# A change to a kernel

A Trainium2 kernel in raw Bass. Each change is traced through the code before it is run; then its result is given, and at the end why.

## The inputs

From the reference program:

~~~python
kernel_name = 'mk_adaln_ffn_d1_seqx_r8_919c57'
~~~

The reference program's inputs, by name, type and shape:

~~~text
x: float32 [16, 128, 128]
fside_Bx1x1024x16_0: float32 [16, 1, 128, 16]
cond_1024: float32 [16, 128]
L0_cond_W: float32 [128, 128]
L0_cond_fc_bias: float32 [128]
L0_ffn_gate_w: float32 [16, 128]
L0_ffn_up_w: float32 [16, 512, 128]
L0_ffn_up_b: float32 [16, 512]
L0_ffn_gw: float32 [16, 512, 128]
L0_ffn_gb: float32 [16, 512]
L0_ffn_down_w: float32 [16, 128, 512]
L0_ffn_down_b: float32 [16, 128]
L0_ffn_sh_gate_w: float32 [256, 128]
L0_ffn_sh_up_w: float32 [256, 128]
L0_ffn_sh_down_w: float32 [128, 256]
~~~

## The kernel

This version passes the check below.

~~~python
from contextlib import ExitStack
import concourse.bass as bass
from concourse import mybir
ALU = mybir.AluOpType
ACT = mybir.ActivationFunctionType
AX_X = mybir.AxisListType.X
F32 = mybir.dt.float32
BF16 = mybir.dt.bfloat16
I32 = mybir.dt.int32
F32R = mybir.dt.float32r
P = 128
B = 16
T = B * P
R = 16
E = 16
CAP = T * 2 // E
CT = CAP // P
F = 512
FC = F // P
SH = 256
SC = SH // P
K = P // E
CH = T // K
HB = CH // P
ROW = P + E
UPPER = [4.0 ** (6 - n) for n in range(7)]
LOWER = [4.0 ** (7 - n) for n in range(8)]
STEPS = len(UPPER) + len(LOWER)
C_WT, C_COND, C_FCB = 0, 128, 144
C_FIRST = C_FCB + 1
C_GATE, C_ID, C_J, C_UNIT = C_FIRST, C_FIRST + 240, C_FIRST + 368, C_FIRST + 370
C_NEXT = C_UNIT + 3 * STEPS
C_N = C_NEXT + 3 * STEPS
WARM = 8
IN_STEPS, OUT_STEPS = range(0, 14), range(2, STEPS)
LOWER_STEPS = range(3, 7)
SLOTS = B - len(OUT_STEPS)
GATE_AT = P - E
B_ONES, B_HALF, B_LOW, B_IOTA = 0, P, 2 * P, 3 * P
B_BLK = B_IOTA + P * B
B_NEG = B_BLK + E * B
B_N = B_NEG + E * B
S_G, S_U, S_D = 0, SH, 2 * SH
S_N = 3 * SH
G_G, G_U, G_GB, G_UB = 0, F, 2 * F, 2 * F + FC
G_N = 2 * F + 2 * FC
def moe_program(nc, xT, fsT, cf, cb, shw, wgu, wd, down_b, out):
    ctx = ExitStack()
    with ctx:
        def sb(name, shape, dt=F32):
            return ctx.enter_context(nc.sbuf_tensor(name, shape, dt))
        def sem(name):
            return ctx.enter_context(nc.semaphore(name))
        table = nc.dram_tensor("h_and_scores", (T, ROW), F32, kind="Internal").ap()
        xT_sb = sb("xT_sb", [P, B, P])
        fsT_sb = sb("fsT_sb", [R, B, P])
        cf_sb = sb("cf_sb", [P, C_N])
        cb_sb = sb("cb_sb", [P, B_N], BF16)
        sh_sb = sb("sh_sb", [P, S_N])
        db_sb = sb("db_sb", [P, E, P])
        wgu_sb = [sb(f"wgu{i}", [P, G_N]) for i in range(4)]
        wd_sb = [sb(f"wd{i}", [P, FC, P]) for i in range(2)]
        biasT = sb("biasT", [P, B])
        weff = sb("weff", [P, B, P])
        hT = sb("hT", [P, T])
        hrow = sb("hrow", [P, B, ROW])
        score = sb("score", [P, CH])
        cand = sb("cand", [P, 3])
        place = sb("place", [P, 1])
        coarse_at = sb("coarse_at", [P, 1])
        place4 = sb("place4", [P, 1])
        passed = sb("passed", [P, 3])
        coarse = sb("coarse", [P, CH], mybir.dt.uint16)
        fine = sb("fine", [P, CH], mybir.dt.uint16)
        higher = sb("higher", [P, CH], BF16)
        same = sb("same", [P, CH], BF16)
        signs = sb("signs", [P, CH])
        hits = sb("hits", [P, 2, CH], BF16)
        cnt = sb("cnt", [P, 4], BF16)
        warm = sb("warm", [P, P], BF16)
        spare = sb("spare", [P, 2])
        rank_cnt = sb("rank_cnt", [P, 3], BF16)
        above = sb("above", [P, CH])
        equal = sb("equal", [P, CH])
        zeros = sb("zeros", [P, CH])
        ranks = sb("ranks", [P, 2, CH])
        slot = sb("slot", [P, CH])
        second = sb("second", [P, E, B])
        row_of = sb("row_of", [P, E, B], BF16)
        parts = sb("parts", [P, CT, 4, E, B], BF16)
        sh_silu = [sb(f"sh_silu{i}", [P, SH]) for i in range(2)]
        sh_up = [sb(f"sh_up{i}", [P, SH]) for i in range(2)]
        sh_act = [sb(f"sh_act{i}", [P, SH]) for i in range(2)]
        first = sb("first", [P, B, P])
        onehot = [sb(f"onehot{i}", [P, P, B], BF16) for i in range(2)]
        parts_of = [sb(f"parts_of{i}", [P, CT * 4, B], BF16) for i in range(2)]
        idx_g = [sb(f"idx_g{i}", [P, CT], I32) for i in range(4)]
        idx_s = [sb(f"idx_s{i}", [P, CT], I32) for i in range(2)]
        rows = [sb(f"rows{i}", [P, CT, ROW]) for i in range(4)]
        weight = [sb(f"weight{i}", [P, CT]) for i in range(4)]
        x_hi = [sb(f"x_hi{i}", [P, CAP], F32R) for i in range(2)]
        x_lo = [sb(f"x_lo{i}", [P, CAP], F32R) for i in range(2)]
        w_hi = [sb(f"w_hi{i}", [P, 2 * F], F32R) for i in range(2)]
        w_lo = [sb(f"w_lo{i}", [P, 2 * F], F32R) for i in range(2)]
        silu = sb("silu", [P, FC, CAP])
        act_sb = [sb(f"act{i}", [P, FC, CAP]) for i in range(2)]
        y_raw = sb("y_raw", [P, CT, P])
        y_sb = [sb(f"y{i}", [P, CT, P]) for i in range(2)]
        down_banks = ctx.enter_context(nc.psum_tensor("down_banks", [P, CT, 512], F32))
        bank = [None if i in (1, 2) else ctx.enter_context(nc.psum_tensor(f"bank{i}", [P, 512], F32))
                for i in range(8)]
        bank[1:3] = down_banks[:, 0, :], down_banks[:, 1, :]
        WT = cf_sb[:, C_WT:C_WT + P]
        ident = cf_sb[:, C_ID:C_ID + P]
        token, token_neg = cf_sb[:, C_J:C_J + 1], cf_sb[:, C_J + 1:C_J + 2]
        ones = cb_sb[:, B_ONES:B_ONES + P]
        half = cb_sb[:, B_HALF:B_HALF + P]
        halves = score[:].bitcast(mybir.dt.uint16).rearrange("p (c two) -> p c two", two=2)
        lower = cb_sb[:, B_LOW:B_LOW + P]
        iota = cb_sb[:, B_IOTA:B_IOTA + P * B].rearrange("p (m b) -> p m b", b=B)
        block_neg = cb_sb[:, B_NEG:B_NEG + E * B].rearrange("p (e b) -> p e b", e=E)
        block_at = cb_sb[:, B_BLK:B_BLK + E * B].rearrange("p (e b) -> p e b", b=B)
        ld_fs, ld_wt, ld_cf, ld_cb, warm_ready = (
            sem("ld_fs"), sem("ld_wt"), sem("ld_cf"), sem("ld_cb"), sem("warm_ready"))
        ld_x = [sem(f"ld_x{g}") for g in range(4)]
        ld_sh, ld_db = sem("ld_sh"), sem("ld_db")
        ld_wgu = [sem(f"ld_wgu{i}") for i in range(4)]
        ld_wd = [sem(f"ld_wd{i}") for i in range(2)]
        bias_ready, lowrank_ready, weff_ready = sem("bias_ready"), sem("lowrank_ready"), sem("weff_ready")
        y_ready, h_ready, hrow_T, hrow_ready = sem("y_ready"), sem("h_ready"), sem("hrow_T"), sem("hrow_ready")
        logits_ready, score_ready, scoreT, hscore_ready = (
            sem("logits_ready"), sem("score_ready"), sem("scoreT"), sem("hscore_ready"))
        counted, counted_act, summed, cand_ready, fine_ready, coarse_ready, higher_ready = (
            sem("counted"), sem("counted_act"), sem("summed"), sem("cand_ready"), sem("fine_ready"),
            sem("coarse_ready"), sem("higher_ready"))
        sh_gu, sh_up_ready, sh_act_ready, sh_down, first_ready = (
            sem("sh_gu"), sem("sh_up_ready"), sem("sh_act_ready"), sem("sh_down"), sem("first_ready"))
        rank_counted, offs_ready, slot_ready, slotT, chain = (
            sem("rank_counted"), sem("offs_ready"), sem("slot_ready"), sem("slotT"), sem("chain"))
        parts_ready, pool_turn, second_ready = sem("parts_ready"), sem("pool_turn"), sem("second_ready")
        act_turn = sem("act_turn")
        table_done = [sem(f"table_done{i}") for i in range(2)]
        first_done = [sem(f"first_done{i}") for i in range(2)]
        onehot_ready, idx_summed, idx_ready = sem("onehot_ready"), sem("idx_summed"), sem("idx_ready")
        gathered = [sem(f"gathered{i}") for i in range(4)]
        idx_kept, parts_of_ready = sem("idx_kept"), sem("parts_of_ready")
        scattered = [sem(f"scattered{i}") for i in range(2)]
        xin_T, x_hi_ready, x_lo_ready = sem("xin_T"), sem("x_hi_ready"), sem("x_lo_ready")
        w_hi_ready, w_lo_ready = sem("w_hi_ready"), sem("w_lo_ready")
        gu_ready, silu_ready, act_ready = sem("gu_ready"), sem("silu_ready"), sem("act_ready")
        down_ready, y_read, y_done = sem("down_ready"), sem("y_read"), sem("y_done")
        def loads(s, e, slots=2):
            return e // slots * s + s
        UNROLL = 4
        TURNS = (E - 4) // UNROLL
        sh_bank = [bank[1], bank[7]]
        def shared_behind(n, finish, start):
            if n in IN_STEPS:
                start(IN_STEPS.index(n))
            if n in OUT_STEPS:
                finish(OUT_STEPS.index(n))
        def shared_slot(n, finish, start):
            if len(OUT_STEPS) + n < B:
                finish(len(OUT_STEPS) + n)
            if len(IN_STEPS) + n < B:
                start(len(IN_STEPS) + n)
        block = ctx.enter_context(nc.Block())
        @block.sync
        def _(sp):
            sp.dma_start(fsT_sb[:], fsT).then_inc(ld_fs, 16)
            for g in range(4):
                sp.dma_start(xT_sb[:, 4 * g:4 * g + 4, :], xT[:, 4 * g:4 * g + 4, :]).then_inc(ld_x[g], 16)
            sp.dma_start(cf_sb[:, C_FIRST:], cf[:, C_FIRST:]).then_inc(ld_cf, 16)
            sp.dma_start(cb_sb[:], cb).then_inc(ld_cb, 16)
            sp.dma_start(sh_sb[:], shw).then_inc(ld_sh, 16)
            for e in range(2):
                sp.dma_start(wgu_sb[e][:], wgu[e]).then_inc(ld_wgu[e], 16)
                sp.dma_start(wd_sb[e][:], wd[e]).then_inc(ld_wd[e], 16)
            for e in range(2, 4):
                sp.dma_start(wgu_sb[e][:], wgu[e]).then_inc(ld_wgu[e], 16)
            sp.dma_start(db_sb[:], down_b.partition_broadcast(P)).then_inc(ld_db, 16)
            sp.wait_ge(hrow_ready, 4)
            sp.wait_ge(hscore_ready, 1)
            trows = table.rearrange("(b p) c -> p b c", p=P)
            for n in range(2):
                sp.dma_start(trows[:, 8 * n:8 * n + 8, :], hrow[:, 8 * n:8 * n + 8, :]).then_inc(table_done[n], 16)
            orows = out.rearrange("b p c -> p b c")
            for n in range(2):
                sp.wait_ge(first_ready, 8 * n + 8)
                sp.dma_start(orows[:, 8 * n:8 * n + 8, :], first[:, 8 * n:8 * n + 8, :]).then_inc(first_done[n], 16)
            def load_gu(e, p):
                sp.wait_ge(act_ready, e * FC - 3 * FC)
                sp.dma_start(wgu_sb[p][:], wgu[bass.ds(e, 1)].rearrange("o p c -> (o p) c")).then_inc(ld_wgu[p], 16)
            def load_d(e, p):
                sp.wait_ge(down_ready, e - 1)
                sp.dma_start(wd_sb[p][:], wd[bass.ds(e, 1)].rearrange("o p c d -> (o p) c d")).then_inc(ld_wd[p], 16)
            with sp.Fori(0, TURNS) as i:
                for u in range(UNROLL):
                    load_gu(i * UNROLL + (4 + u), u)
                    load_d(i * UNROLL + (2 + u), u % 2)
            for e in range(E - 2, E):
                load_d(e, e % 2)
            for s in scattered:
                sp.wait_ge(s, 16 * CT * E // 2)
        @block.tensor
        def _(pe):
            def keep_warm(n, to=bank[7]):
                for _ in range(n):
                    pe.matmul(to[:, :], nc.const_aps.tensor(1.0, [P, P], BF16),
                              nc.const_aps.tensor(1.0, [P, 512], BF16), start=True, stop=True)
            keep_warm(WARM)
            def low_rank(g):
                for n in range(4):
                    f = fsT_sb[:, 4 * g + n, :]
                    mm = pe.matmul(bank[g][:, n * P:(n + 1) * P], f, f, start=True, stop=True)
                mm.then_inc(lowrank_ready, 1)
                keep_warm(1)
            def project(g):
                pe.wait_ge(weff_ready, g + 1)
                pe.wait_ge(ld_x[g], 16)
                for n in range(4):
                    mm = pe.matmul(bank[4 + g][:, n * P:(n + 1) * P], weff[:, 4 * g + n, :],
                                   xT_sb[:, 4 * g + n, :], start=True, stop=True)
                mm.then_inc(y_ready, 1)
            def logits(g):
                for k in range(g * 4 // HB, (g + 1) * 4 // HB):
                    pe.wait_ge(h_ready, max(HB * (k + 1), 4))
                    at = C_GATE + GATE_AT - E * k
                    mm = pe.matmul(bank[4][:, 0:CH], cf_sb[:, at:at + P], hT[:, k * CH:(k + 1) * CH],
                                   start=(k == 0), stop=(k == K - 1))
                if g == 3:
                    mm.then_inc(logits_ready, 1)
            def h_rows(g):
                for b in range(4 * g, 4 * g + 4):
                    tr = pe.transpose(bank[g][:, b % 4 * P:(b % 4 + 1) * P], hT[:, b * P:(b + 1) * P], ident)
                tr.then_inc(hrow_T, 1)
            pe.wait_ge(ld_fs, 16)
            low_rank(0)
            low_rank(1)
            project(0)
            low_rank(2)
            project(1)
            low_rank(3)
            project(2)
            pe.wait_ge(ld_cf, 16)
            logits(0)
            project(3)
            h_rows(0)
            logits(1)
            h_rows(1)
            logits(2)
            logits(3)
            h_rows(2)
            h_rows(3)
            def shared_in(t):
                if t > 1:
                    pe.wait_ge(sh_up_ready, t - 1)
                for c in range(2 * SC):
                    mm = pe.matmul(sh_bank[t % 2][:, c * P:(c + 1) * P], sh_sb[:, c * P:(c + 1) * P],
                                   hT[:, t * P:(t + 1) * P], start=True, stop=True)
                mm.then_inc(sh_gu, 1)
            def shared_out(t, chunks=range(SC)):
                if 0 in chunks:
                    if t:
                        pe.wait_ge(first_ready, t)
                    pe.matmul(bank[2][:, 0:P], xT_sb[:, t, :], ident, start=True, stop=False)
                    pe.wait_ge(sh_act_ready, t + 1)
                for c in chunks:
                    mm = pe.matmul(bank[2][:, 0:P], sh_act[t % 2][:, c * P:(c + 1) * P],
                                   sh_sb[:, S_D + c * P:S_D + (c + 1) * P], start=False, stop=(c == SC - 1))
                if SC - 1 in chunks:
                    mm.then_inc(sh_down, 1)
            def sum_counts(n):
                pe.wait_ge(counted, n + 1)
                if n >= len(UPPER):
                    pe.wait_ge(higher_ready, 1)
                    pe.matmul(bank[0][:, 0:3], ones, cnt[:, 3:4].broadcast_to([P, 3]), start=True, stop=False)
                pe.matmul(bank[0][:, 0:2], ones, cnt[:, 0:2], start=n < len(UPPER), stop=n < len(UPPER))
                pe.wait_ge(counted_act, n + 1)
                pe.matmul(bank[0][:, 2:3], half, cnt[:, 2:3], start=n < len(UPPER), stop=True).then_inc(summed, 1)
            pe.wait_ge(ld_cb, 16)
            pe.wait_ge(ld_sh, 16)
            pe.wait_ge(hrow_ready, 3)
            keep_warm(4)
            pe.wait_ge(score_ready, 1)
            for h in range(HB):
                tr = pe.transpose(bank[5][:, h * P:(h + 1) * P], score[:, h * P:(h + 1) * P], ident)
            tr.then_inc(scoreT, 1)
            keep_warm(5)
            for n in range(STEPS):
                sum_counts(n)
                if n - 1 in OUT_STEPS:
                    shared_out(OUT_STEPS.index(n - 1), [SC - 1])
                shared_behind(n, lambda t: shared_out(t, range(SC - 1)), shared_in)
            shared_out(len(OUT_STEPS) - 1, [SC - 1])
            slot_n = iter(range(SLOTS))
            def shared_next():
                shared_slot(next(slot_n), shared_out, shared_in)
            pe.wait_ge(rank_counted, 1)
            pe.matmul(bank[0][:, 8:10], lower, rank_cnt[:, 1:3], start=True, stop=False)
            pe.matmul(bank[0][:, 8:10], ones, rank_cnt[:, 0:2], start=False, stop=True).then_inc(offs_ready, 1)
            shared_next()
            pe.wait_ge(slot_ready, 1)
            for h in range(HB):
                tr = pe.transpose(bank[3][:, h * P:(h + 1) * P], slot[:, h * P:(h + 1) * P], ident)
            tr.then_inc(slotT, 1)
            keep_warm(6, bank[6])
            def sum_indices(e, p, ahead):
                pe.wait_ge(onehot_ready, e + 1)
                pe.wait_ge(parts_of_ready, e + 1)
                if ahead:
                    pe.wait_ge(idx_ready, e)
                for b in range(B):
                    mm = pe.matmul(bank[0][:, 0:4 * CT], onehot[p][:, :, b],
                                   parts_of[p][:, :, b],
                                   start=(b == 0), stop=(b == B - 1))
                mm.then_inc(idx_summed, 1)
            def transpose_rows(e, slot, ahead):
                pe.wait_ge(gathered[slot], loads(16 * CT, e, 4))
                if ahead:
                    pe.wait_ge(x_lo_ready, e)
                for c in range(CT):
                    tr = pe.transpose(bank[3][:, c * P:(c + 1) * P], rows[slot][:, c, 0:P], ident)
                tr.then_inc(xin_T, 1)
            def gate_up(e, p, ahead):
                pe.wait_ge(x_lo_ready, e + 1)
                pe.wait_ge(w_lo_ready, e * 2 + 2)
                for f in range(FC):
                    if ahead:
                        pe.wait_ge(act_ready, e * FC + (f + 1 - FC))
                    for n in range(2):
                        w = slice(n * F + f * P, n * F + (f + 1) * P)
                        to = bank[4 + f][:, n * CAP:(n + 1) * CAP]
                        pe.matmul(to, w_hi[p][:, w], x_hi[p][:], start=True, stop=False)
                        pe.matmul(to, w_hi[p][:, w], x_lo[p][:], start=False, stop=False)
                        mm = pe.matmul(to, w_lo[p][:, w], x_hi[p][:], start=False, stop=True)
                    mm.then_inc(gu_ready, 1)
            def down(e, p, ahead, by_tile=False):
                pe.wait_ge(ld_wd[p], loads(16, e))
                if ahead:
                    pe.wait_ge(y_read, e)
                for f in range(FC):
                    pe.wait_ge(act_ready, e * FC + (f + 1))
                    for c in range(CT):
                        mm = pe.matmul(down_banks[:, c, 0:P], act_sb[p][:, f, c * P:(c + 1) * P],
                                       wd_sb[p][:, f, :], start=(f == 0), stop=(f == FC - 1))
                        if by_tile and f == FC - 1:
                            mm.then_inc(down_ready, 1)
                if not by_tile:
                    mm.then_inc(down_ready, 1)
            def expert(e, p, next_slot):
                transpose_rows(e + 1, next_slot, True)
                gate_up(e, p, True)
                sum_indices(e + 3, 1 - p, True)
                down(e, p, True)
            sum_indices(0, 0, False)
            shared_next()
            keep_warm(2, bank[6])
            sum_indices(1, 1, True)
            shared_next()
            keep_warm(4, bank[6])
            sum_indices(2, 0, True)
            keep_warm(4, bank[6])
            transpose_rows(0, 0, False)
            pe.wait_ge(sh_up_ready, B)
            gate_up(0, 0, False)
            transpose_rows(1, 1, True)
            sum_indices(3, 1, True)
            pe.wait_ge(first_ready, B)
            down(0, 0, False)
            with pe.Fori(0, TURNS) as i:
                for u in range(UNROLL):
                    expert(i * UNROLL + (1 + u), (1 + u) % 2, (2 + u) % 4)
            for e in range(E - 3, E):
                if e + 1 < E:
                    transpose_rows(e + 1, (e + 1) % 4, True)
                gate_up(e, e % 2, True)
                down(e, e % 2, True, e == E - 1)
        @block.scalar
        def _(act):
            act.dma_start(cf_sb[:, 0:C_FIRST], cf[:, 0:C_FIRST]).then_inc(ld_wt, 16)
            act.wait_ge(warm_ready, 1)
            act.activation(spare[:, 0:1], warm[:, 0:1], ACT.Gelu)
            act.wait_ge(bias_ready, 1)
            for b in range(B):
                if b % 4 == 0:
                    act.wait_ge(y_ready, b // 4 + 1)
                act.activation(hT[:, b * P:(b + 1) * P], bank[4 + b // 4][:, b % 4 * P:(b % 4 + 1) * P],
                               ACT.Gelu, bias=biasT[:, b:b + 1]).then_inc(h_ready, 1)
            def upper_weights(e, n, p, slot, ahead):
                if n == 0:
                    act.wait_ge(ld_wgu[slot], loads(16, e, 4))
                    if ahead:
                        act.wait_ge(gu_ready, e * FC - FC)
                act.activation(w_hi[p][:, n * F:(n + 1) * F], wgu_sb[slot][:, n * F:(n + 1) * F], ACT.Copy
                               ).then_inc(w_hi_ready, 1)
            for n in range(2):
                upper_weights(0, n, 0, 0, False)
            act.wait_ge(logits_ready, 1)
            act.activation(score[:], bank[4][:, 0:CH], ACT.Sigmoid).then_inc(score_ready, 1)
            act.wait_ge(score_ready, 1)
            def second_part():
                act.wait_ge(second_ready, 1)
                act.activation(parts[:, 1, 2], second[:], ACT.Copy, scale=token).then_inc(parts_ready, 1)
                act.activation(parts[:, 0, 2], second[:], ACT.Copy, scale=token_neg).then_inc(parts_ready, 1)
            def count_third(n):
                act.wait_ge(cand_ready, n + 1)
                if n:
                    act.wait_ge(summed, n)
                if n == 1:
                    act.wait_ge(coarse_ready, 1)
                if n == len(UPPER):
                    act.wait_ge(fine_ready, 1)
                with nc.allow_low_precision(reason="integers up to 256"):
                    data = (coarse[:] if n else halves[:, :, 1]) if n < len(UPPER) else fine[:]
                    act.activation(signs[:], data, ACT.Sign,
                                   bias=cand[:, 2:3], accum_out=cnt[:, 2:3]).then_inc(counted_act, 1)
            def shared_read(t):
                act.wait_ge(sh_gu, t + 1)
                if t > 1:
                    act.wait_ge(sh_act_ready, t - 1)
                act.activation(sh_silu[t % 2][:], sh_bank[t % 2][:, 0:SH], ACT.Silu)
                act.activation(sh_up[t % 2][:], sh_bank[t % 2][:, SH:2 * SH], ACT.Copy).then_inc(sh_up_ready, 1)
            def shared_y(t):
                act.wait_ge(sh_down, t + 1)
                act.activation(first[:, t, :], bank[2][:, 0:P], ACT.Copy).then_inc(first_ready, 1)
            count_third(0)
            act.activation(coarse[:], halves[:, :, 1], ACT.Copy).then_inc(coarse_ready, 1)
            act.activation(spare[:, 1:2], warm[:, 0:1], ACT.Silu)
            for n in range(1, STEPS):
                count_third(n)
                shared_behind(n - 1, shared_y, shared_read)
                if n == 1:
                    act.wait_ge(scoreT, 1)
                    act.activation(hrow[:, :, P:ROW].rearrange("p (k h) e -> p h k e", h=HB),
                                   bank[5][:, 0:CH].rearrange("p (h k e) -> p h k e", h=HB, k=K), ACT.Copy
                                   ).then_inc(hscore_ready, 1)
            def copy_parts(e, p, ahead):
                if ahead:
                    act.wait_ge(idx_summed, e - 1)
                    act.sem_inc(act_turn, 1)
                act.activation(parts_of[p][:], parts[:, :, :, bass.ds(e, 1), :].rearrange(
                    "p n q o b -> p (n q o) b"), ACT.Copy).then_inc(parts_of_ready, 1)
            shared_behind(STEPS - 1, shared_y, shared_read)
            for n in range(2):
                upper_weights(1, n, 1, 1, False)
            for n in range(SLOTS):
                if n == 1:
                    second_part()
                    act.wait_ge(parts_ready, 6)
                    copy_parts(0, 0, False)
                    copy_parts(1, 1, False)
                shared_slot(n, shared_y, shared_read)
            copy_parts(2, 0, True)
            def read_rows(e, p, slot, ahead):
                act.wait_ge(gathered[slot], loads(16 * CT, e, 4))
                act.activation(weight[slot][:],
                               rows[slot][:, :, bass.ds(P + e, 1)].rearrange("p c o -> p (c o)"), ACT.Copy)
                act.wait_ge(xin_T, e + 1)
                if ahead:
                    act.wait_ge(gu_ready, e * FC - FC)
                act.activation(x_hi[p][:], bank[3][:, 0:CAP], ACT.Copy).then_inc(x_hi_ready, 1)
            def silus(e, p, slot, ahead):
                for f in range(FC):
                    act.wait_ge(gu_ready, e * FC + (f + 1))
                    if ahead:
                        act.wait_ge(act_ready, e * FC + (f + 1 - FC))
                    act.activation(silu[:, f, :], bank[4 + f][:, 0:CAP], ACT.Silu,
                                   bias=wgu_sb[slot][:, G_GB + f:G_GB + f + 1]).then_inc(silu_ready, 1)
            def keep_indices(e, p, slot):
                act.wait_ge(idx_ready, e + 1)
                act.wait_ge(scattered[p], e // 2 * (16 * CT))
                act.activation(idx_s[p][:], idx_g[slot][:], ACT.Copy).then_inc(idx_kept, 1)
            def scaled(e, p, slot):
                act.wait_ge(y_read, e + 1)
                for c in range(CT):
                    y = act.activation(y_sb[p][:, c, :], y_raw[:, c, :], ACT.Copy,
                                       scale=weight[slot][:, c:c + 1])
                y.then_inc(y_done, 1)
            read_rows(0, 0, 0, False)
            silus(0, 0, 0, False)
            copy_parts(3, 1, True)
            read_rows(1, 1, 1, False)
            keep_indices(0, 0, 0)
            upper_weights(2, 0, 0, 2, True)
            read_rows(2, 0, 2, True)
            scaled(0, 0, 0)
            with act.Fori(0, TURNS) as i:
                for u in range(UNROLL):
                    e = i * UNROLL + (1 + u)
                    copy_parts(e + 3, u % 2, True)
                    silus(e, 1 - u % 2, (1 + u) % 4, True)
                    keep_indices(e, 1 - u % 2, (1 + u) % 4)
                    upper_weights(e + 1, 1, u % 2, (2 + u) % 4, True)
                    upper_weights(e + 2, 0, 1 - u % 2, (3 + u) % 4, True)
                    read_rows(e + 2, 1 - u % 2, (3 + u) % 4, True)
                    scaled(e, 1 - u % 2, (1 + u) % 4)
            for e in range(E - 3, E):
                silus(e, e % 2, e % 4, True)
                keep_indices(e, e % 2, e % 4)
                if e + 1 < E:
                    upper_weights(e + 1, 1, (e + 1) % 2, (e + 1) % 4, True)
                if e + 2 < E:
                    upper_weights(e + 2, 0, e % 2, (e + 2) % 4, True)
                    read_rows(e + 2, e % 2, (e + 2) % 4, True)
                if e + 1 < E:
                    scaled(e, e % 2, e % 4)
            for c in range(CT):
                act.wait_ge(y_read, E + c)
                act.activation(y_sb[1][:, c, :], y_raw[:, c, :], ACT.Copy, scale=weight[3][:, c:c + 1]
                               ).then_inc(y_done, 1)
        @block.gpsimd
        def _(pool):
            def shared_mul(t, p, ahead):
                pool.wait_ge(sh_up_ready, t + 1)
                if ahead:
                    pool.wait_ge(sh_down, t - 1)
                pool.tensor_tensor(sh_act[p][:], sh_silu[p][:], sh_up[p][:], ALU.mult).then_inc(sh_act_ready, 1)
            pool.memset(parts[:, 1, 0:2], 0.0)
            pool.wait_ge(ld_cb, 16)
            pool.tensor_copy(parts[:, 0, 1], block_at).then_inc(parts_ready, 1)
            for t in range(2):
                shared_mul(t, t, False)
            with pool.Fori(1, len(IN_STEPS) // 2) as i:
                for u in range(2):
                    shared_mul(i * 2 + u, u, True)
            pool.wait_ge(second_ready, 1)
            pool.tensor_tensor(parts[:, 1, 3], second[:], block_at, ALU.mult).then_inc(parts_ready, 1)
            pool.tensor_tensor(parts[:, 0, 3], second[:], block_neg, ALU.mult).then_inc(parts_ready, 1)
            shared_mul(B - 2, 0, True)
            def gather(e, slot, ahead):
                pool.wait_ge(idx_ready, e + 1)
                if ahead:
                    pool.wait_ge(x_hi_ready, e - 3)
                pool.sem_inc(pool_turn, 1)
                for c in range(CT):
                    pool.indirect_dma_start(rows[slot][:, c, :], None, table,
                                            bass.IndirectOffsetOnAxis(ap=idx_g[slot][:, c:c + 1], axis=0)
                                            ).then_inc(gathered[slot], 16)
            def add_rows(p, c):
                pool.indirect_dma_start(out.rearrange("b p c -> (b p) c"),
                                        bass.IndirectOffsetOnAxis(ap=idx_s[p][:, c:c + 1], axis=0),
                                        y_sb[p][:, c, :], None, compute_op=ALU.add).then_inc(scattered[p], 16)
            def scatter(e, p):
                pool.wait_ge(y_done, e + 1)
                pool.wait_ge(scattered[1 - p], (e + 1) // 2 * (16 * CT))
                pool.sem_inc(pool_turn, 1)
                for c in range(CT):
                    add_rows(p, c)
            for n in range(2):
                pool.wait_ge(table_done[n], 16)
            gather(0, 0, False)
            shared_mul(B - 1, 1, True)
            gather(1, 1, False)
            gather(2, 2, False)
            gather(3, 3, False)
            for n in range(2):
                pool.wait_ge(first_done[n], 16)
            scatter(0, 0)
            with pool.Fori(0, TURNS) as i:
                for u in range(UNROLL):
                    gather(i * UNROLL + (4 + u), u, True)
                    scatter(i * UNROLL + (1 + u), (1 + u) % 2)
            for e in range(E - 3, E - 1):
                scatter(e, e % 2)
            pool.wait_ge(scattered[0], E // 2 * (16 * CT))
            for c in range(CT):
                pool.wait_ge(y_done, E + c)
                add_rows(1, c)
        @block.vector
        def _(dve):
            linked = [0]
            def link(ins):
                linked[0] += 1
                ins.then_inc(chain, 1)
                dve.wait_ge(chain, linked[0])
            dve.memset(warm[:], 0.0).then_inc(warm_ready, 1)
            dve.memset(zeros[:], 0.0)
            dve.memset(rank_cnt[:], 0.0)
            dve.wait_ge(ld_wt, 16)
            dve.tensor_scalar(biasT[:], cf_sb[:, C_COND:C_COND + B], cf_sb[:, C_FCB:C_FCB + 1], None, ALU.add
                              ).then_inc(bias_ready, 1)
            for g in range(4):
                dve.wait_ge(lowrank_ready, g + 1)
                dve.scalar_tensor_tensor(weff[:, 4 * g:4 * g + 4, :],
                                         bank[g][:, :].rearrange("p (b o) -> p b o", b=4), 1.0 / (P * R),
                                         WT[:, None, :].broadcast_to([P, 4, P]), ALU.mult, ALU.add
                                         ).then_inc(weff_ready, 1)
            for g in range(4):
                dve.wait_ge(hrow_T, g + 1)
                dve.tensor_copy(hrow[:, 4 * g:4 * g + 4, 0:P], bank[g][:, :].rearrange("p (b o) -> p b o", b=4)
                                ).then_inc(hrow_ready, 1)
            def lower_weights(e, n, p, slot):
                dve.wait_ge(w_hi_ready, e * 2 + (n + 1))
                dve.tensor_tensor(w_lo[p][:, n * F:(n + 1) * F], wgu_sb[slot][:, n * F:(n + 1) * F],
                                  w_hi[p][:, n * F:(n + 1) * F], ALU.subtract).then_inc(w_lo_ready, 1)
            dve.wait_ge(ld_cf, 16)
            link(dve.tensor_copy(cand[:], cf_sb[:, C_NEXT:C_NEXT + 3]))
            dve.engine_nop().then_inc(cand_ready, 1)
            dve.wait_ge(ld_cb, 16)
            dve.tensor_scalar(parts[:, 0, 0], block_at, 0.0, token, ALU.mult, ALU.add).then_inc(parts_ready, 1)
            dve.wait_ge(score_ready, 1)
            for n in range(STEPS):
                upper = n < len(UPPER)
                data = (coarse[:] if n else halves[:, :, 1]) if upper else fine[:]
                first_step = n in (0, len(UPPER))
                last_step = n in (len(UPPER) - 1, STEPS - 1)
                if n == 1:
                    dve.wait_ge(coarse_ready, 1)
                if n == len(UPPER):
                    dve.tensor_scalar(higher[:], coarse[:], coarse_at[:], None, ALU.is_gt, ALU.add,
                                      accum_out=cnt[:, 3:4]).then_inc(higher_ready, 1)
                for j in range(2):
                    c = dve.tensor_scalar(hits[:, j, :], data, cand[:, j:j + 1], -CH / 2, ALU.is_ge, ALU.add,
                                          accum_out=cnt[:, j:j + 1])
                c.then_inc(counted, 1)
                if n == len(UPPER) + 1:
                    dve.tensor_scalar(same[:], coarse[:], coarse_at[:], None, ALU.is_equal)
                if not first_step:
                    link(dve.tensor_scalar(place4[:], place[:], 4.0, None, ALU.mult))
                if n in LOWER_STEPS:
                    m = LOWER_STEPS.index(n)
                    w = slice(m * F // 2, (m + 1) * F // 2)
                    dve.wait_ge(w_hi_ready, m // 2 + 1)
                    part = dve.tensor_tensor(w_lo[0][:, w], wgu_sb[0][:, w], w_hi[0][:, w], ALU.subtract)
                    if m % 2:
                        part.then_inc(w_lo_ready, 1)
                dve.wait_ge(summed, n + 1)
                link(dve.tensor_scalar(passed[:], bank[0][:, 0:3], float(CAP - T // 2),
                                       0.0 if first_step else place4[:], ALU.is_ge, ALU.add,
                                       accum_out=place[:]))
                if not last_step:
                    unit = C_UNIT + 3 * n
                    nxt = C_NEXT + 3 * (n + 1)
                    dve.scalar_tensor_tensor(cand[:], cf_sb[:, unit:unit + 3], place[:],
                                             cf_sb[:, nxt:nxt + 3], ALU.mult, ALU.add).then_inc(cand_ready, 1)
                    dve.wait_ge(cand_ready, n + 2)
                elif upper:
                    dve.scalar_tensor_tensor(fine[:], coarse[:], place[:], halves[:, :, 0], ALU.is_equal,
                                             ALU.mult).then_inc(fine_ready, 1)
                    dve.tensor_copy(coarse_at[:], place[:])
                    nxt = C_NEXT + 3 * (n + 1)
                    dve.tensor_copy(cand[:], cf_sb[:, nxt:nxt + 3]).then_inc(cand_ready, 1)
                    dve.wait_ge(cand_ready, n + 2)
            dve.scalar_tensor_tensor(above[:], fine[:], place[:], higher[:], ALU.is_gt, ALU.add)
            link(dve.scalar_tensor_tensor(equal[:], fine[:], place[:], same[:], ALU.is_equal, ALU.mult))
            dve.tensor_tensor_scan(ranks[:, 0, :], above[:], zeros[:], 0.0, ALU.add, ALU.add)
            link(dve.tensor_tensor_scan(ranks[:, 1, :], equal[:], zeros[:], 0.0, ALU.add, ALU.add))
            dve.tensor_copy(rank_cnt[:, 1:3], ranks[:, :, CH - 1]).then_inc(rank_counted, 1)
            dve.wait_ge(offs_ready, 1)
            dve.scalar_tensor_tensor(above[:], ranks[:, 0, :], bank[0][:, 8:9], above[:], ALU.add, ALU.mult)
            link(dve.scalar_tensor_tensor(equal[:], ranks[:, 1, :], bank[0][:, 9:10], equal[:], ALU.add, ALU.mult))
            dve.tensor_tensor(slot[:], above[:], equal[:], ALU.add).then_inc(slot_ready, 1)
            lower_weights(1, 0, 1, 1)
            dve.wait_ge(slotT, 1)
            at = bank[3][:, 0:CH].rearrange("p (b e) -> p e b", e=E)
            dve.tensor_scalar(second[:], at, float(P), None, ALU.is_gt).then_inc(second_ready, 1)
            dve.wait_ge(second_ready, 1)
            link(dve.scalar_tensor_tensor(row_of[:], second[:], -float(P), at, ALU.mult, ALU.add))
            def one_hot(e, p, ahead):
                if ahead:
                    dve.wait_ge(idx_summed, e - 1)
                dve.tensor_tensor(onehot[p][:], iota, row_of[:, bass.ds(e, 1), :].broadcast_to([P, P, B]),
                                  ALU.is_equal).then_inc(onehot_ready, 1)
            def indices(e, slot, ahead):
                dve.wait_ge(idx_summed, e + 1)
                if ahead:
                    dve.wait_ge(gathered[slot], loads(16 * CT, e - 4, 4))
                    dve.wait_ge(idx_kept, e - 3)
                pair = bank[0][:, 0:4 * CT].rearrange("p (n q) -> p n q", q=4)
                with nc.allow_low_precision(reason="token numbers"):
                    dve.tensor_reduce(idx_g[slot][:], pair, AX_X, ALU.add).then_inc(idx_ready, 1)
            def gated(e, p, slot, ahead):
                if ahead:
                    dve.wait_ge(down_ready, e - 1)
                for f in range(FC):
                    dve.wait_ge(silu_ready, e * FC + (f + 1))
                    dve.scalar_tensor_tensor(act_sb[p][:, f, :], bank[4 + f][:, CAP:2 * CAP],
                                             wgu_sb[slot][:, G_UB + f:G_UB + f + 1], silu[:, f, :],
                                             ALU.add, ALU.mult).then_inc(act_ready, 1)
            def lower_rows(e, p):
                dve.wait_ge(x_hi_ready, e + 1)
                dve.tensor_tensor(x_lo[p][:], bank[3][:, 0:CAP], x_hi[p][:], ALU.subtract).then_inc(x_lo_ready, 1)
            def biased(e):
                dve.wait_ge(down_ready, e + 1)
                dve.wait_ge(y_done, e)
                dve.tensor_tensor(y_raw[:], down_banks[:, :, 0:P],
                                  db_sb[:, bass.ds(e, 1), :].broadcast_to([P, CT, P]), ALU.add
                                  ).then_inc(y_read, 1)
            one_hot(0, 0, False)
            lower_weights(1, 1, 1, 1)
            indices(0, 0, False)
            one_hot(1, 1, False)
            one_hot(2, 0, True)
            indices(1, 1, False)
            one_hot(3, 1, True)
            indices(2, 2, False)
            dve.wait_ge(ld_db, 16)
            lower_rows(0, 0)
            gated(0, 0, 0, False)
            indices(3, 3, False)
            lower_rows(1, 1)
            biased(0)
            with dve.Fori(0, TURNS) as i:
                for u in range(UNROLL):
                    e = i * UNROLL + (1 + u)
                    p = (1 + u) % 2
                    one_hot(e + 3, 1 - p, True)
                    lower_rows(e + 1, 1 - p)
                    lower_weights(e + 1, 0, 1 - p, (2 + u) % 4)
                    gated(e, p, (1 + u) % 4, True)
                    lower_weights(e + 1, 1, 1 - p, (2 + u) % 4)
                    indices(e + 3, u, True)
                    biased(e)
            for e in range(E - 3, E):
                if e + 1 < E:
                    lower_rows(e + 1, 1 - e % 2)
                    lower_weights(e + 1, 0, 1 - e % 2, (e + 1) % 4)
                gated(e, e % 2, e % 4, True)
                if e + 1 < E:
                    lower_weights(e + 1, 1, 1 - e % 2, (e + 1) % 4)
                if e + 1 < E:
                    biased(e)
            dve.wait_ge(y_done, E - 1)
            for c in range(CT):
                dve.wait_ge(down_ready, E + c)
                dve.tensor_tensor(y_raw[:, c, :], down_banks[:, c, 0:P], db_sb[:, E - 1, :], ALU.add
                                  ).then_inc(y_read, 1)
def kernel(x, fside_Bx1x1024x16_0, cond_1024, L0_cond_W, L0_cond_fc_bias, L0_ffn_gate_w, L0_ffn_up_w, L0_ffn_up_b,
           L0_ffn_gw, L0_ffn_gb, L0_ffn_down_w, L0_ffn_down_b, L0_ffn_sh_gate_w, L0_ffn_sh_up_w, L0_ffn_sh_down_w):
    import ml_dtypes
    import numpy as np
    import concourse.bacc as bacc
    from concourse.bass_utils import run_bass_kernel_spmd
    f32 = np.float32
    p = np.arange(P)
    cf = np.zeros((P, C_N), f32)
    cf[:, C_WT:C_WT + P] = np.transpose(L0_cond_W)
    cf[:, C_COND:C_COND + B] = np.transpose(cond_1024)
    cf[:, C_FCB] = L0_cond_fc_bias
    cf[:, C_GATE + GATE_AT:C_GATE + GATE_AT + E] = np.transpose(L0_ffn_gate_w)
    cf[:, C_ID:C_ID + P] = np.eye(P)
    cf[:, C_J] = p
    cf[:, C_J + 1] = -p
    for n in range(STEPS):
        unit = (UPPER + LOWER)[n]
        cf[:, C_UNIT + 3 * n:C_UNIT + 3 * n + 3] = unit, unit, -unit
        cf[:, C_NEXT + 3 * n:C_NEXT + 3 * n + 3] = unit, 2 * unit, 0.5 - 3 * unit
    cb = np.zeros((P, B_N), f32)
    same = p[:, None] % E == p[None, :] % E
    cb[:, B_ONES:B_ONES + P] = same
    cb[:, B_HALF:B_HALF + P] = 0.5 * same
    cb[:, B_LOW:B_LOW + P] = same & (p[:, None] // E < p[None, :] // E)
    cb[:, B_IOTA:B_IOTA + P * B] = np.repeat(p + 1, B)
    cb[:, B_BLK:B_BLK + E * B] = np.tile((P * np.arange(B)).reshape(K, HB).T.ravel(), E)
    cb[:, B_NEG:B_NEG + E * B] = -cb[:, B_BLK:B_BLK + E * B]
    cb = cb.astype(ml_dtypes.bfloat16)
    def down_layout(w):
        h = w.shape[-1]
        v = np.swapaxes(np.asarray(w), -1, -2)
        v = v.reshape(v.shape[:-2] + (h // P, P, P))
        return np.ascontiguousarray(np.moveaxis(v, -3, -2))
    def bias_layout(v):
        return np.moveaxis(np.asarray(v).reshape(E, FC, P), 1, 2)
    arrays = {
        "xT": np.ascontiguousarray(np.transpose(x, (2, 0, 1))),
        "fsT": np.ascontiguousarray(np.transpose(np.asarray(fside_Bx1x1024x16_0)[:, 0], (2, 0, 1))),
        "cf": cf,
        "cb": cb,
        "shw": np.concatenate([np.transpose(L0_ffn_sh_gate_w), np.transpose(L0_ffn_sh_up_w),
                               down_layout(L0_ffn_sh_down_w).reshape(P, SH)], axis=1),
        "wgu": np.concatenate([np.swapaxes(np.asarray(L0_ffn_gw), 1, 2), np.swapaxes(np.asarray(L0_ffn_up_w), 1, 2),
                               bias_layout(L0_ffn_gb), bias_layout(L0_ffn_up_b)], axis=2),
        "wd": down_layout(L0_ffn_down_w),
        "down_b": np.ascontiguousarray(L0_ffn_down_b),
    }
    nc = bacc.Bacc("TRN2", target_bir_lowering=False, num_devices=1)
    args = [nc.dram_tensor(f"in_{n}", a.shape, mybir.dt.from_np(a.dtype), kind="ExternalInput").ap()
            for n, a in arrays.items()]
    out = nc.dram_tensor("out_0", (B, P, P), F32, kind="ExternalOutput").ap()
    moe_program(nc, *args, out)
    r = run_bass_kernel_spmd(nc, [{f"in_{n}": a for n, a in arrays.items()}], core_ids=[0])
    return r.results[0]["out_0"]
~~~

## The check

Each version is built for the chip and then run in the instruction-level simulator with its race detector on. The run must end, and the outputs must be finite and agree with the reference within bounds. A version can fail by a data race, a semaphore race, a deadlock, NaN or inf, wrong values, a read of memory that it has not written, or a refusal by the build. The simulator fills memory that was never written with NaN and refuses most reads of bytes that still belong to an earlier tile.

## Change 1, to the kernel above

~~~diff
--- before.py
+++ after.py
@@ -32,7 +32,8 @@
 C_NEXT = C_UNIT + 3 * STEPS
 C_N = C_NEXT + 3 * STEPS
 WARM = 8
-IN_STEPS, OUT_STEPS = range(0, 14), range(2, STEPS)
+IN_STEPS = [0, 1, 2, 3, 5, 6, 7, 8, 10, 11, 12, 13]
+OUT_STEPS = [2, 4, 5, 6, 7, 8, 9, 10, 12, 13, 14]
 LOWER_STEPS = range(3, 7)
 SLOTS = B - len(OUT_STEPS)
 GATE_AT = P - E
@@ -304,7 +305,7 @@
             for h in range(HB):
                 tr = pe.transpose(bank[3][:, h * P:(h + 1) * P], slot[:, h * P:(h + 1) * P], ident)
             tr.then_inc(slotT, 1)
-            keep_warm(6, bank[6])
+            shared_next()
             def sum_indices(e, p, ahead):
                 pe.wait_ge(onehot_ready, e + 1)
                 pe.wait_ge(parts_of_ready, e + 1)
@@ -355,12 +356,11 @@
                 down(e, p, True)
             sum_indices(0, 0, False)
             shared_next()
-            keep_warm(2, bank[6])
             sum_indices(1, 1, True)
             shared_next()
-            keep_warm(4, bank[6])
             sum_indices(2, 0, True)
-            keep_warm(4, bank[6])
+            shared_next()
+            keep_warm(3, bank[6])
             transpose_rows(0, 0, False)
             pe.wait_ge(sh_up_ready, B)
             gate_up(0, 0, False)
@@ -447,10 +447,11 @@
             for n in range(SLOTS):
                 if n == 1:
                     second_part()
+                shared_slot(n, shared_y, shared_read)
+                if n == 1:
                     act.wait_ge(parts_ready, 6)
                     copy_parts(0, 0, False)
                     copy_parts(1, 1, False)
-                shared_slot(n, shared_y, shared_read)
             copy_parts(2, 0, True)
             def read_rows(e, p, slot, ahead):
                 act.wait_ge(gathered[slot], loads(16 * CT, e, 4))
@@ -524,10 +525,11 @@
             with pool.Fori(1, len(IN_STEPS) // 2) as i:
                 for u in range(2):
                     shared_mul(i * 2 + u, u, True)
+            shared_mul(B - 4, 0, True)
             pool.wait_ge(second_ready, 1)
             pool.tensor_tensor(parts[:, 1, 3], second[:], block_at, ALU.mult).then_inc(parts_ready, 1)
             pool.tensor_tensor(parts[:, 0, 3], second[:], block_neg, ALU.mult).then_inc(parts_ready, 1)
-            shared_mul(B - 2, 0, True)
+            shared_mul(B - 3, 1, True)
             def gather(e, slot, ahead):
                 pool.wait_ge(idx_ready, e + 1)
                 if ahead:
@@ -550,8 +552,9 @@
             for n in range(2):
                 pool.wait_ge(table_done[n], 16)
             gather(0, 0, False)
+            shared_mul(B - 2, 0, True)
+            gather(1, 1, False)
             shared_mul(B - 1, 1, True)
-            gather(1, 1, False)
             gather(2, 2, False)
             gather(3, 3, False)
             for n in range(2):
~~~

### Trace

1. Hunks in order.
 - IN_STEPS and OUT_STEPS become lists of 12 and 11 steps; SLOTS follows as 16 - 11 = 5. This moves shared tiles over sh_bank (banks 1 and 7), bank 2, sh_silu, sh_up, sh_act, and the semaphores sh_gu, sh_up_ready, sh_act_ready, sh_down, first_ready.
 - PE, after the slot transposes: keep_warm on bank 6 becomes shared_next().
 - PE, around sum_indices: two keep_warm calls go, and a shared_next() plus keep_warm(3) follow sum_indices(2).
 - ACT: shared_slot moves ahead of the parts_ready wait and copy_parts(0), copy_parts(1).
 - Pool: shared_mul(12) is added before the second_ready wait; shared_mul(13) takes the place of 14 after it.
 - Pool: shared_mul(14) follows gather(0), and shared_mul(15) follows gather(1).

2. Are the multiplications complete, with matching parity? Pool runs t = 0, 1, then `pool.Fori(1, len(IN_STEPS) // 2)` = 1..5, giving t = 2..11. Then come B-4 = 12 (buffer 0), B-3 = 13 (buffer 1), 14 (0), 15 (1). All 16 are present, once each, and every buffer equals t % 2.

3. Lists instead of ranges: `n in IN_STEPS` and `.index` work on lists. Step pairs, IN: 0:0, 1:1, 2:2, 3:3, 5:4, 6:5, 7:6, 8:7, 10:8, 11:9, 12:10, 13:11. OUT: 2:0, 4:1, 5:2, 6:3, 7:4, 8:5, 9:6, 10:7, 12:8, 13:9, 14:10.

4. Can a search step hang? At step n PE runs sum_counts(n), which needs counted_act n+1, so ACT has passed count_third(n) and is free to run shared_behind(n-1). PE's first chunk of shared_out(u) needs `sh_act_ready, t + 1`, hence ACT's shared_read(u), whose IN step must be at most n-1. First trip: out 0 at step 2, in 0 at step 0. Middle: out 4 at step 7, in 4 at step 5. Last: out 10 at step 14, in 10 at step 12. Every pair has a gap of at least two steps, so none waits on the future.

5. Skipped steps 3 and 11 in OUT: the second chunk is issued where `n - 1 in OUT_STEPS`. Tile 0 opens at step 2 and closes at 3; tile 1 opens at 4 and closes at 5; tile 7 opens at 10 and closes at 11. Step 14 is in the list, and `shared_out(len(OUT_STEPS) - 1, [SC - 1])` closes tile 10. For the next opening, first_ready comes from shared_y in ACT's shared_behind at that OUT step, whose sh_down is already issued. Bank 2 therefore never holds two open groups; the sums of counts use bank 0.

6. Buffer reuse: shared_in(t) overwrites sh_bank[t % 2] after `sh_up_ready, t - 1`, so tile t-2 has been read. shared_read(t) waits for sh_act_ready t-1, so multiplication t-2 has read its inputs. shared_mul(t) waits for sh_down t-1, so PE has finished tile t-2. These waits count tiles rather than steps, so the new schedule cannot loosen them. Data stays ordered.

7. Slots, numerically: shared_slot(n) finishes 11+n while below 16 (n = 0..4), and starts 12+n while below 16 (n = 0..3). PE's five shared_next calls are: slot 0 after offs_ready; slot 1 after slotT; slot 2 after sum_indices(0); slot 3 after sum_indices(1); slot 4 after sum_indices(2). `iter(range(SLOTS))` has exactly five values, so the iterator is not exhausted.

8. Slot 0. PE: shared_out(11) needs first_ready 11 (shared_y(10), in ACT's shared_behind(14)) and sh_act_ready 12 (multiplication 11, last of the Pool loop). Then shared_in(12). ACT: shared_y(11), shared_read(12). Pool: shared_mul(12) needs sh_up_ready 13 and sh_down 11. It runs before the second_ready wait, and nothing in it needs second_ready.

9. Slot 1. PE sends slotT before the slot, so DVE can produce second_ready. ACT runs second_part, then shared_y(12) and shared_read(13). PE's shared_out(12) needs sh_act_ready 13, which Pool gave in step 8. After that ACT waits `parts_ready, 6`: one from Pool's block_at copy, one from DVE, two from ACT, two from Pool after second_ready. Pool's two do not depend on tile 13, so this is met. copy_parts(0) and copy_parts(1) raise parts_of_ready to 2.

10. Slots 2 and 3. PE passes sum_indices(0), then shared_out(13) needs multiplication 13; Pool does it before its table_done waits. gather(0) needs idx_ready 1, from DVE's indices(0), fed by sum_indices(0). Multiplication 14 then follows. PE passes sum_indices(1) with parts_of_ready 2, then shared_out(14) with sh_act_ready 15, then shared_in(15). ACT matches with shared_y(13), shared_read(14), shared_y(14), shared_read(15). gather(1) needs idx_ready 2 from sum_indices(1), so multiplication 15 follows too.

11. Slot 4: does ACT reach copy_parts(2) before PE needs it? PE's next call is `sum_indices(2, 0, True)`, which holds `pe.wait_ge(parts_of_ready, e + 1)`, that is 3. Two increments exist, from copies 0 and 1. The third is `copy_parts(2, 0, True)`, which ACT's code places after `for n in range(SLOTS)`. With SLOTS = 5 the trip n = 4 runs shared_y(15) first: `act.wait_ge(sh_down, t + 1)`, that is 16.

12. Who gives sh_down its sixteenth increment? Each shared_out raises it once, on the last chunk; tiles 0..14 give 15. Tile 15 is finished only in PE's slot 4, and the diff puts that shared_next() after sum_indices(2). So PE waits for parts_of_ready 3 from ACT, while ACT waits for sh_down 16 from PE. The overview page of the Trainium skill gives each engine its own instruction stream, synchronised only through semaphores, so neither can step past its wait. In the old code SLOTS = 3 and the last slot preceded sum_indices(2), so the cycle is new.

13. Could anything else free it? DVE's indices(2) waits for idx_summed 3, which the blocked call gives. Pool stops in gather(2) on idx_ready 3. SP's output store needs first_ready 16, which needs shared_y(15). No other instruction increments sh_down or parts_of_ready.

14. Remaining edits: removed keep_warm calls on bank 6 carry no semaphore, and bank 6 is next written by gate_up with start=True. keep_warm(3) lies behind the block. No operand changes type or memory.

15. Weighing: steps 4 to 10 show ordered data and satisfiable waits up to sum_indices(2). The cycle of steps 11 and 12 depends on no timing and is met on every schedule, before any output is complete. The forecast is a hang, with PE at parts_of_ready 3 and ACT at sh_down 16.

Verdict before the run: it deadlocks (chance of passing: 2 in 100).

### Result

The version deadlocked.

~~~text
DeadlockException: Deadlock detected!
simulate(): machine quiescent with 7 timeline(s) still parked — deadlock:
  Core 0: PE waits for ACT, ACT waits for PE.
  The program has branches, so an instruction said to be still to come may never run.
  Core 0: PE is stuck at I-544 (EventSemaphore, just before kernel.py:315): parts_of_ready (Sem161) is 2 and must be >= 3. ACT I-1384 (Activation, kernel.py:442) would add 1, but comes 2 instructions after I-1381, where ACT is stuck; 5 more instructions would add to it.
  Core 0: ACT is stuck at I-1381 (Activation, kernel.py:426): sh_down (Sem138) is 15 and must be >= 16. PE I-565 (Matmult, kernel.py:270) would add 1, but comes 19 instructions after I-544, where PE is stuck.
  Core 0: DVE is stuck at I-2240 (TensorReduce, kernel.py:675): idx_summed (Sem154) is 2 and must be >= 3. PE I-560 (Matmult, kernel.py:315) would add 1, but comes 16 instructions after I-544, where PE is stuck; 5 more instructions would add to it.
  Core 0: PL is stuck at I-1870 (EventSemaphore, just before kernel.py:539): idx_ready (Sem155) is 2 and must be >= 3. DVE I-2240 (TensorReduce, kernel.py:675) would add 1, but DVE is stuck at it; 5 more instructions would add to it.
  Core 0: SP is stuck at I-74 (DMACopy, kernel.py:191): first_ready (Sem139) is 15 and must be >= 16. ACT I-1381 (Activation, kernel.py:426) would add 1, but ACT is stuck at it.
~~~

## Trying a fix

Steps 11 and 12 found it: PE stands at parts_of_ready 2 of 3, ACT at sh_down 15 of 16. A repair must issue copy_parts(2) after ACT's slot 3 and before slot 4. Reordering ACT keeps the changed slot placement on PE.

~~~diff
--- before.py
+++ after.py
@@ -453,5 +453,6 @@
                     copy_parts(0, 0, False)
                     copy_parts(1, 1, False)
-            copy_parts(2, 0, True)
+                if n == SLOTS - 2:
+                    copy_parts(2, 0, True)
             def read_rows(e, p, slot, ahead):
                 act.wait_ge(gathered[slot], loads(16 * CT, e, 4))
~~~

copy_parts(2) waits for idx_summed 1, given by sum_indices(0) before PE's slot 2, so parts_of[0] is free. It supplies parts_of_ready 3; PE then closes tile 15, using multiplication 15 behind gather(1), and sh_down reaches 16. Copy counts stay the same. A later wait or race hidden by the stop is the remaining risk, but bank 1 and bank 7 are guarded by first_ready and sh_up_ready 16, so a pass is expected. Chance of passing: 93 in 100.

The patched version passed the check.

The run confirms that the reordered copy removes the deadlock and that no race or further hang follows; the patched version was not run on a chip. The patch cures the fault and keeps all five PE slots where the change put them. "A repair must issue copy_parts(2) after ACT's slot 3" is too strong: before slot 2 or 3 its `idx_summed` wait is also met, and PE's last `shared_next()` could instead precede `sum_indices(2, 0, True)`.

## Why change 1 failed

The deciding rule is that two engines may not each wait for an increment that stands behind the other's wait. It follows from the waits in the code and from the separate instruction streams that step 12 takes from the Trainium skill. Before the change, PE's last slot preceded `sum_indices(2, 0, True)`, so ACT could finish its slots before the third copy was needed. A chip would hang too, since every instruction that has yet to raise either count stands behind one of the two blocked waits (not run).

The trace in hindsight. The trace's forecast of a hang was right, and steps 11 and 12 decided it. The engines that step 13 calls parked also match the message.

One sentence is too broad: step 13 says that no other instruction increments sh_down or parts_of_ready, while the message counts five more that would add to parts_of_ready. Those are later `copy_parts` calls in ACT's own stream, behind the wait where it is stuck, so they cannot free PE and the step's conclusion stands.

Step 14 also has a false clause: bank 6 is not next written by `gate_up`. The kept `keep_warm(3, bank[6])` writes it first, with `start=True` and on the same engine, ahead of `gate_up`. No engine reads bank 6 between them, so the step's conclusion that these edits are harmless stands.

The failing run also settles that slots 0 to 3 complete. The patched version's pass shows that the waits behind the block, slot 4 included, can be met, and no second fault appeared.

To carry over. When a change moves a piece of work behind a call on one engine, list the waits inside that call. No increment that they need may stand, on any engine, behind a wait for the moved work.
